# A change to a kernel

A Trainium2 kernel in raw Bass. Each change is traced through the code before it is run; then its result is given, and at the end why.

## The inputs

From the reference program:

~~~python
kernel_name = 'mk_decoder_postln_d1_seqx_r4_22a567'
~~~

The reference program's inputs, by name, type and shape:

~~~text
x: float32 [4, 512, 512]
itok_BxS_13_99985: int32 [4, 512]
ctx_2048: float32 [4, 512, 512]
L0_attn_w_attn: float32 [512, 1536]
L0_attn_b_attn: float32 [1536]
L0_attn_w_proj: float32 [512, 512]
L0_attn_b_proj: float32 [512]
L0_ffn_Wr: float32 [512, 8]
L0_ffn_Wg: float32 [8, 512, 352]
L0_ffn_Wu: float32 [8, 512, 352]
L0_ffn_Wd: float32 [8, 352, 512]
L0_ffn_Sg: float32 [512, 1408]
L0_ffn_Su: float32 [512, 1408]
L0_ffn_Sd: float32 [1408, 512]
L0_ffn_Wsg: float32 [512, 1]
~~~

## The kernel

This version passes the check below. Parts that the changes do not touch are left out, as marked.

~~~python
from contextlib import ExitStack
import numpy as np
import concourse.bass as bass
from concourse import mybir
F32 = mybir.dt.float32
F32R = mybir.dt.float32r
F16 = mybir.dt.float16
BF16 = mybir.dt.bfloat16
I32 = mybir.dt.int32
U32 = mybir.dt.uint32
ALU = mybir.AluOpType
ACT = mybir.ActivationFunctionType
# ... lines 13 to 15 left out
ONE = 1
BELOW_ALL = -1e30
def attention_steps(B, QT, NG):
    def product(kind, *at):
        return [(kind, *at, part) for part in range(3)]
# ... lines 21 to 28 left out
    steps = []
# ... lines 30 to 36 left out
    for s in range(NG):
        b, at = s // 4, s % 4
        fill = []
        if at == 0 and b:
            for i in range(QT):
                fill += product("V", b, i)
        if at == 1:
            turn = [("XT", b + 1, i) for i in range(QT)] if b + 1 < B else []
            out = [product("PR", b - 1, i) for i in range(QT)] if b else [[]] * QT
            fill += turn[:2] + out[0] + out[1] + out[2] + turn[2:] + out[3]
            if b:
                fill += [("LN1", b - 1, i) for i in range(QT)]
        if s == NG - 2:
            fill += [("CW", n) for n in range(5)]
        if s == NG - 1:
            fill += [("CW", n) for n in range(5, 9)]
# ... lines 53 to 62 stand in the diff
                steps += [("M", s)]
        if not head:
            steps += p1[:2] + [("M", s)]
            p1 = p1[2:]
        else:
            p1 = p1[4:]
        if s:
            for n, j in enumerate(order):
                steps += [("PV", s - 1, j)] + p1[n:n + 1] + p2[n:n + 1]
                if n == 1 and at == 3 and b:
                    steps += [("LZ", b)]
            p1, p2 = p1[4:], p2[4:]
        p2 = [x for pair in zip(p1, p2) for x in pair] + p2[len(p1):]
        keep = 0 if len(fill) > 4 or s == NG - 1 else 3
        left = p2[len(p2) - keep:]
        p2 = p2[:len(p2) - keep]
# ... lines 79 to 95 stand in the diff
    steps += [("PV", NG - 1, j) for j in order] + [("NH", 0), ("CW", 9), ("NH", 1)]
    steps += product("PR", b, 0) + product("PR", b, 1) + [("LN1", b, 0)]
    steps += product("PR", b, 2) + [("LN2", b, 0), ("LN1", b, 1), ("ST", b, 0)]
    steps += product("PR", b, 3) + [("LN1", b, 2), ("LN2", b, 1), ("LN1", b, 3), ("ST", b, 1)]
    for i in (2, 3):
        steps += [("LN2", b, i), ("ST", b, i)]
    steps += [("CW", n) for n in range(10, 16)]
    return steps
def attention_phase(nc, sems, acc, store, ident, powm, pos, table, x, w_attn, b_attn, w_proj, b_proj, tokens, ctx_w, sorted_x1, sorted_x2):
    B, T, C = x.shape
    H, D = 16, 32
    KC = C // P
    QT = T // P
    G = H // 4
    NG = B * G
# ... lines 111 to 115 left out
    NT = B * QT
    NS = table.shape[2]
    steps = attention_steps(B, QT, NG)
# ... lines 119 to 127 left out
    hi_order = {}
    for s in steps:
        if s[0] in ("XT", "CW") or (s[0] in ("Q", "K") and s[-1] == 2):
            hi_order[s[:-1] if s[0] in ("Q", "K") else s] = len(hi_order)
# ... lines 132 to 153 left out
    with ExitStack() as ctx:
        def sb(name, shape, dt):
            return ctx.enter_context(nc.sbuf_tensor(f"attn_{name}", shape, dt))
        def sem(name):
            return sems.enter_context(nc.semaphore(f"attn_{name}"))
# ... lines 159 to 220 left out
        w_in = [sem(f"w_in{n}") for n in range(4)]
        wp_in = sem("wp_in")
        z_rest_in = sem("z_rest_in")
        w_hi_done = sem("w_hi_done")
        w_lo_done = sem("w_lo_done")
        bqk_in = sem("bqk_in")
        bias_in = sem("bias_in")
# ... lines 228 to 234 stand in the diff
        hi_done = sem("hi_done")
        stack_in = sem("stack_in")
        s_full = sem("s_full")
        max_done = sem("max_done")
        e_full = sem("e_full")
        exp_done = sem("exp_done")
        mask_done = sem("mask_done")
# ... lines 242 to 245 left out
        yl_done = sem("yl_done")
        zsum_done = sem("zsum_done")
        stats_done = sem("stats_done")
        mv_done = sem("mv_done")
        veps_done = sem("veps_done")
        rstd_done = sem("rstd_done")
        x1_done = sem("x1_done")
# ... lines 253 to 259 stand in the diff
            def load_x(b, i):
                if b > 1:
                    was = ("XT", b - 1, i + 2)
                    sp.wait_ge(sh_full[bank_of[was]], use_of[was] + 1)
                sp.dma_start(x_in[:, i % 2, :], x[b, i * P:(i + 1) * P, :]).then_inc(x_ready[i % 2], 16)
            for n in range(2):
                sp.dma_start(raw[0][:, 2 * n:2 * n + 2, :], w_attn[2 * n * P:(2 * n + 2) * P, 0:C].rearrange("(k p) n -> p k n", p=P)).then_inc(w_in[n], 16)
# ... lines 267 to 272 stand in the diff
            sp.dma_start(bp[:], b_proj.partition_broadcast(P)).then_inc(bias_in, 16)
            sp.wait_ge(w_lo_done, 2)
            sp.dma_start(p_f[:, 0:4, :], w_proj.rearrange("(k p) n -> p k n", p=P)).then_inc(wp_in, 16)
            pieces = [(rows, done, n, min(n + 3, rows.shape[0] // P))
                      for rows, done in ((sorted_x1, clear1_done), (sorted_x2, clear2_done))
                      for n in range(0, rows.shape[0] // P, 3)]
            n_clear1, n_clear2 = (sum(piece[1] is done for piece in pieces) for done in (clear1_done, clear2_done))
# ... lines 280 to 283 left out
            def load_cw(n):
# ... lines 285 to 287 left out
                elif n == 3:
                    was = ("V", B - 1, QT - 1)
                    sp.wait_ge(sh_free[bank_of[was]], use_of[was] + 1)
                else:
                    was = ("XT", B - 1, n + 2) if n < 2 else ("CW", n - 4)
# ... lines 293 to 295 left out
            for s in steps:
                if s[0] in ("Q", "K") and s[-1] == 2:
                    qk, g = "QK".index(s[0]), s[1]
                    sp.wait_ge(sh_free[bank_of[s[:2]]], use_of[s[:2]] + 1)
                    if g >= 3 and qk == 0:
                        sp.wait_ge(e_full, UNITS * (g - 2))
                    dst = (qS, kS)[qk][g % 3]
                    parts = (ch_hi, ch_hi, ch_lo) if qk == 0 else (ch_hi, ch_lo, ch_hi)
                    if qk == 1 and g < 2:
# ... lines 305 to 319 stand in the diff
                    load_cw(s[1] + 4)
            sp.wait_ge(x1_out, 16 * QT * B)
        @block.gpsimd
        def _(pool):
            pool.memset(ident[:], 0.0).then_inc(zero_ready, 1)
            pool.wait_ge(zero_ready, 1)
            pool.affine_select(out=ident[:], in_=ident[:], compare_op=ALU.not_equal, fill=1.0, base=0,
# ... lines 327 to 348 left out
            for n, part in enumerate(kS):
                if n:
                    pool.wait_ge(onehot_done, n)
                pool.tensor_copy(part[AUX:AUX + 4, :, :],
                                 onehot[AUX:AUX + 4, :].unsqueeze(2).broadcast_to([4, 4, T])).then_inc(onehot_done, 1)
            pool.wait_ge(onehot_done, 3)
            for s in steps:
                kind = s[0]
                if kind == "P2":
# ... lines 358 to 361 left out
                    at = blocks[:, 0:1, :] if u < 4 else blocks[:, 0:4:3, :] if u < 8 else blocks[:, 0:4:2, :]
                    pool.affine_select(out=at, in_=at, compare_op=ALU.is_ge, fill=drop, base=0,
                                       pattern=[[0, at.shape[1]], [1, P]], channel_multiplier=-1).then_inc(mask_done, 1)
                elif kind == "YH":
                    g = s[1]
                    pool.wait_ge(yh_done, g + 1)
                    pool.tensor_tensor(yT_lo[:, g % 4, :], y_f, yT_hi[:, g % 4, :].bitcast(F32), ALU.subtract).then_inc(yl_done, 1)
                elif kind == "ZB":
                    b = s[1]
                    if b == 0:
                        pool.wait_ge(bias_in, 32)
                        for i in range(QT):
                            pool.wait_ge(x0_in[i], 16)
# ... lines 375 to 384 left out
                elif kind == "ST":
# ... lines 386 to 391 left out
                    pool.indirect_dma_start(out=sorted_x1, out_offset=bass.IndirectOffsetOnAxis(ap=pos[:, t:t + 1], axis=0),
# ... lines 393 to 398 left out
        def _(pe):
# ... lines 400 to 413 left out
                a, c = ((0, 0), (1, 0), (0, 1))[s[-1]]
                for k in range(KC):
                    last = pe.matmul(out, lhs[a](k), rhs[c](k), start=(s[-1] == 0 and k == 0), stop=(s[-1] == 2 and k == KC - 1))
                give(s, last)
            for s in steps:
                kind = s[0]
                if kind == "XT":
# ... lines 421 to 427 stand in the diff
                    for k in range(KC):
                        last = pe.transpose(out[:, k * P:(k + 1) * P], rows[:, k * P:(k + 1) * P], ident[:])
                    give(s, last)
                elif kind == "CW":
                    n = s[1]
                    out = take(s)
                    pe.wait_ge(*cw_landed(n))
# ... lines 435 to 460 left out
                elif kind == "PR":
                    b, i = s[1:3]
                    t0 = i * P
                    if (b, i, s[-1]) == (B - 1, QT // 2, 0):
                        pe.wait_ge(yl_done, 4 * B + 1)
# ... lines 466 to 523 left out
        def _(act):
# ... lines 525 to 527 left out
            for s in steps:
                kind = s[0]
                if s == ("XT", 0, 0):
                    for n in range(2):
                        act.wait_ge(w_in[n], 16)
                        act.copy(w_hi[:, 2 * n:2 * n + 2, 0:C], raw[0][:, 2 * n:2 * n + 2, :]).then_inc(w_hi_done, 1)
                if s == ("Q", 0, 0):
                    for n in (1, 2):
                        act.wait_ge(w_in[n + 1], 16)
                        act.copy(w_hi[:, :, n * C:(n + 1) * C], raw[n]).then_inc(w_hi_done, 1)
                    act.wait_ge(bqk_in, 16)
                if kind == "XT":
                    i = s[2]
                    act.wait_ge(sh_full[bank_of[s]], use_of[s] + 1)
                    act.copy(xT_hi[:, :, i * P:(i + 1) * P], psT[:, bank_of[s], :].rearrange("p (k t) -> p k t", k=KC)).then_inc(hi_done, 1)
                    if s[1] and i < 2:
                        act.dma_start(x_in[:, i, :], x[s[1], (i + 2) * P:(i + 3) * P, :]).then_inc(x_ready[i], 16)
                elif kind == "CW":
                    e, k = s[1] // KC, s[1] % KC
                    act.wait_ge(sh_full[bank_of[s]], use_of[s] + 1)
                    act.copy(cw_hi[:, e, :, k * P:(k + 1) * P],
                             psT[:, bank_of[s], :].rearrange("p (c n) -> p c n", c=KC)).then_inc(hi_done, 1)
                elif kind in ("Q", "K") and s[-1] == 2:
                    g = s[1]
                    qk = "QK".index(kind)
                    act.wait_ge(sh_full[bank_of[s[:2]]], use_of[s[:2]] + 1)
                    if qk == 0 and g:
# ... lines 555 to 563 stand in the diff
                        act.wait_ge(sh_free[bank_of[s[:2]]], use_of[s[:2]] + 1)
                        for i in range(4):
                            act.dma_start(kS[g % 3][D:2 * D, i, :].bitcast(F32),
                                          ch_lo[i * D:(i + 1) * D, 1, :].bitcast(F32)).then_inc(stack_in, 16)
                    if s == ("K", 0, 2):
                        act.wait_ge(wp_in, 16)
                        act.copy(wp_hi[:], p_f[:, 0:4, :]).then_inc(w_hi_done, 1)
# ... lines 571 to 583 left out
                elif kind == "YH":
# ... lines 585 to 589 left out
                    act.copy(yT_hi[:, g % 4, :], y_f).then_inc(yh_done, 1)
                elif kind == "NH":
                    g, at = NG - 1, slice(s[1] * T // 2, (s[1] + 1) * T // 2)
                    act.wait_ge(norm_done, g + s[1] + 1)
                    act.copy(yT_hi[:, g % 4, at], y_f[:, at]).then_inc(yh_done, 1)
        @block.vector
        def _(dve):
# ... lines 597 to 601 left out
            def full(ap, shape, at):
                return ap.unsqueeze(at).broadcast_to(shape)
            for s in steps:
                kind = s[0]
                if s == ("XT", 0, 0):
                    for n in range(2):
                        part = (slice(None), slice(2 * n, 2 * n + 2), slice(0, C))
                        dve.wait_ge(w_hi_done, n + 1)
                        dve.tensor_tensor(w_lo[part], raw[0][:, 2 * n:2 * n + 2, :], w_hi[part].bitcast(F32), ALU.subtract).then_inc(w_lo_done, 1)
                if s in (("Q", 0, 0), ("K", 0, 0)):
                    n = 1 + "QK".index(s[0])
                    part = (slice(None), slice(None), slice(n * C, (n + 1) * C))
                    dve.wait_ge(w_hi_done, n + 2)
                    dve.tensor_tensor(w_lo[part], raw[n], w_hi[part].bitcast(F32), ALU.subtract).then_inc(w_lo_done, 1)
                if s == ("Q", 0, 0):
                    dve.wait_ge(consts_ready, 4)
                if kind == "XT":
                    i = s[2]
                    dst = (slice(None), slice(None), slice(i * P, (i + 1) * P))
                    dve.wait_ge(hi_done, hi_order[s] + 1)
                    dve.tensor_tensor(xT_lo[dst], psT[:, bank_of[s], :].rearrange("p (k t) -> p k t", k=KC),
                                      xT_hi[dst].bitcast(F32), ALU.subtract).then_inc(sh_free[bank_of[s]], 1)
                elif kind == "CW":
                    e, k = s[1] // KC, s[1] % KC
                    dst = (slice(None), e, slice(None), slice(k * P, (k + 1) * P))
                    dve.wait_ge(hi_done, hi_order[s] + 1)
                    dve.tensor_tensor(cw_lo[dst], psT[:, bank_of[s], :].rearrange("p (c n) -> p c n", c=KC),
                                      cw_hi[dst].bitcast(F32), ALU.subtract).then_inc(sh_free[bank_of[s]], 1)
                elif kind == "RT1":
# ... lines 631 to 636 left out
                    then(dve.tensor_tensor(sel.rearrange("p t e -> p e t"), above[:, 0:E, :], above[:, 1:E + 1, :], ALU.subtract))
# ... lines 638 to 668 left out
                elif kind in ("Q", "K") and s[-1] == 2:
                    g = s[1]
                    qk = "QK".index(kind)
                    if s == ("Q", 0, 2):
                        dve.wait_ge(bqk_in, 16)
                    dve.wait_ge(hi_done, hi_order[s[:2]] + 1)
                    dve.scalar_tensor_tensor(ch_lo[:, qk, :], psT[:, bank_of[s[:2]], :], bqk[:, qk * G + g % 4:qk * G + g % 4 + 1],
                                             ch_hi[:, qk, :].bitcast(F32), ALU.add, ALU.subtract).then_inc(sh_free[bank_of[s[:2]]], 1)
                elif kind == "V" and s[-1] == 2:
# ... lines 678 to 681 left out
                    if s == ("V", 0, 2, 2):
                        dve.wait_ge(w_hi_done, 5)
                        dve.tensor_tensor(wp_lo[:], p_f[:, 0:4, :], wp_hi[:].bitcast(F32), ALU.subtract).then_inc(w_lo_done, 1)
# ... lines 685 to 693 left out
                elif kind == "NORM":
                    g, part = s[1:]
                    if part == 0:
                        dve.wait_ge(pv_done, QT * (g + 1))
                        dve.transpose(flip, psN[:]).then_inc(flip_done, 1)
                    elif part == 1:
# ... lines 700 to 708 left out
                elif kind == "NH":
                    g, half = NG - 1, s[1]
                    at, n = slice(half * T // 2, (half + 1) * T // 2), T // D // 2
                    blocks = flip[:, at].rearrange("p (a d) -> p a d", d=D)
# ... lines 713 to 716 left out
                    dve.transpose(flip[:, at], psN[:, at]).then_inc(flip_done, 1)
# ... lines 718 to 722 left out
                    dve.tensor_tensor(y_f[:, at], psO[:, at], flip[:, at], ALU.mult).then_inc(norm_done, 1)
                    dve.wait_ge(yh_done, g + half + 1)
                    dve.tensor_tensor(yT_lo[:, g % 4, at], y_f[:, at], yT_hi[:, g % 4, at].bitcast(F32), ALU.subtract).then_inc(yl_done, 1)
# ... lines 726 to 739 left out
                elif kind == "LN2":
                    b, i = s[1:]
                    dve.wait_ge(rstd_done, b * QT + i + 1)
                    dve.tensor_scalar(z[:, i, :], z[:, i, :], mv[:, i, 0:1], rstd[:, i:i + 1],
                                      ALU.subtract, ALU.mult).then_inc(x1_done, 1)
# ... lines 745 to 755 left out
def chosen_phase(nc, sems, store, ident, powm, table, C, sorted_x, sorted_y, E):
    KC = C // P
    NS = table.shape[2]
    with ExitStack() as ctx:
        def sb(name, shape, dt):
            return ctx.enter_context(nc.sbuf_tensor(f"chosen_{name}", shape, dt))
        def sem(name):
            return sems.enter_context(nc.semaphore(f"chosen_{name}"))
# ... lines 764 to 800 left out
        def _(sp):
            def load_x(s):
                sp.dma_start(xs[:, s % 4, :], sorted_x[s * P:(s + 1) * P, :]).then_inc(xs_in[s % 4], 16)
            for s in range(4):
                load_x(s)
            for s in range(NS):
                sp.wait_ge(x2_done, s + 1)
                sp.dma_start(sorted_y[s * P:(s + 1) * P, :], z[:, s % 4, :]).then_inc(stored[s % 4], 16)
                if s + 4 < NS:
                    sp.wait_ge(z_done, s + 1)
                    load_x(s + 4)
# ... lines 812 to 817 left out
        def _(pe):
# ... lines 819 to 825 left out
            def weights(s):
                e = pe.value_load(table[0:1, 0, s:s + 1], min_val=0, max_val=E - 1)
                return [lambda k, w=w: w[:, bass.ds(e, 1), k, :].rearrange("p a n -> p (a n)") for w in (w_hi, w_lo)]
# ... lines 829 to 861 left out
        def _(act):
            def high_x(s):
# ... lines 864 to 866 left out
                act.copy(xT_hi[s % 2][:], psX[:, s % 2, :].rearrange("p (k n) -> p k n", k=KC)).then_inc(x_high, 1)
            high_x(0)
            for s in range(NS):
# ... lines 870 to 878 left out
                act.copy(hT_hi[s % 2][:], psH[:, s % 2, :].rearrange("p (k n) -> p k n", k=KC)).then_inc(h_high, 1)
        @block.vector
        def _(dve):
            def low_x(s):
                dve.wait_ge(x_high, s + 1)
                dve.tensor_tensor(xT_lo[s % 2][:], psX[:, s % 2, :].rearrange("p (k n) -> p k n", k=KC),
                                  xT_hi[s % 2][:].bitcast(F32), ALU.subtract).then_inc(x_low, 1)
# ... lines 886 to 899 left out
            def normalise(s):
                dve.wait_ge(rstd_done, s + 1)
                dve.tensor_scalar(z[:, s % 4, :], z[:, s % 4, :], mv[:, s % 2, 0:1], rstd[:, s % 2:s % 2 + 1],
                                  ALU.subtract, ALU.mult).then_inc(x2_done, 1)
            low_x(0)
            for s in range(NS):
# ... lines 906 to 914 left out
                dve.tensor_tensor(hT_lo[s % 2][:], psH[:, s % 2, :].rearrange("p (k n) -> p k n", k=KC),
                                  hT_hi[s % 2][:].bitcast(F32), ALU.subtract).then_inc(h_low, 1)
# ... lines 917 to 921 left out
def routed_phase(nc, sems, ident, powm, acc, x2_in, chosen_pos, chosen_y, chosen_stored, out_dram, sorted_x, sorted_y, router, experts, shared):
    NT, C = acc.shape[1:]
    KC = C // P
    E, F, TOP = experts[0].shape[0], experts[0].shape[2], 2
    FC = -(-F // P)
    rows = [min(P, F - f * P) for f in range(FC)]
    full = F // P
    NS = TOP * NT + E - 1
    CH = shared[0].shape[1] // P
    RW = E + 1
    QN = 512
    NQ = NT * P // QN
    QT = QN // P
    HALF = NQ // 2
    steps = [(q, c) for q in range(NQ) for c in range(CH)]
    PART = HALF * CH
    WG, WD = KC * F, FC * C
    WU = 2 * KC * P
    with ExitStack() as ctx:
        def sb(name, shape, dt):
            return ctx.enter_context(nc.sbuf_tensor(f"routed_{name}", shape, dt))
        def sem(name):
            return sems.enter_context(nc.semaphore(f"routed_{name}"))
        first = sb("first", [P, 2 * KC * HALF * QN], F32R)
        later = sb("later", [P, 2 * KC * HALF * QN], F32R)
        SW, GW = 2 * (WU + C), 2 * WG
        AT = 2 * SW - 2 * GW
        sraw = sb("sraw", [P, 2, WU + C], F32)
        gu_raw = sb("gu_raw", [P, GW], F32)
        held = sb("held", [P, AT + 4 * GW], F32R)
        s_hi, s_lo = (held[:, n * SW:(n + 1) * SW].rearrange("p (b w) -> p b w", b=2) for n in range(2))
        gu_hi, gu_lo = (held[:, AT:].rearrange("p (b h w) -> p b h w", b=2, h=2)[:, :, n, :] for n in range(2))
# ... lines 954 to 958 left out
        x_hi, x_lo = (part[:].rearrange("p b (k n) -> p b k n", k=KC) for part in (h_hi, h_lo))
# ... lines 960 to 963 left out
        pos = [sb(f"pos{k}", [P, NT], U32) for k in range(TOP)]
        coef = [sb(f"coef{k}", [P, NT], F32) for k in range(TOP)]
        gate = sb("gate", [P, NT], F32)
        sel = [sb(f"sel{k}", [P, NT, E], F32) for k in range(TOP)]
# ... lines 968 to 985 left out
        lg = gu_raw[:, 0:NT * RW].rearrange("p (t e) -> p t e", t=NT)
        ex, pr, rank, picked, posf, within, total = (gu_raw[:, 256 + 128 * n:256 + 128 * (n + 1)].rearrange("p (t e) -> p t e", t=NT)
                                                     for n in range(7))
        counted = gu_raw[:, 256 + 128 * 5:256 + 128 * 7]
        pre = gu_raw[:, 1216:1216 + (NT + 1) * E].rearrange("p (t e) -> p t e", e=E)
        more = gu_raw[:, 1408:1408 + E * NT].rearrange("p (e t) -> p e t", e=E)
        before = gu_raw[:, 1536:1536 + E * E].rearrange("p (e f) -> p e f", e=E)
        row, picked1, ntile, ends, base = (gu_raw[:, 1600 + 16 * n:1600 + 16 * (n + 1)] for n in range(5))
        ntile, base, ends = ntile[:, 0:E], base[:, 0:E], ends[:, 0:E + 1]
        some = gu_raw[0:1, 1680:1680 + E]
        iota_s = gu_raw[0:1, 1700:1700 + NS]
        tabf = gu_raw[0:1, 1740:1740 + 3 * NS].rearrange("p (r s) -> p r s", r=3)
        past = gu_raw[0:1, 1860:1860 + NS * (E - 1)].rearrange("p (s e) -> p s e", e=E - 1)
        lgT = gu_raw[0:RW, 2140:2140 + QN]
# ... lines 1000 to 1036 left out
        s_h = sem("s_h")
# ... lines 1038 to 1042 left out
        gu_in = [sem("gate_in"), sem("up_in")]
        gu_high = sem("gu_high")
        gu_low = sem("gu_low")
# ... lines 1046 to 1060 left out
        got_in = [sem(f"got_in{r}") for r in range(4)]
        added = sem("added")
        stats_done = sem("stats_done")
        mv_done = sem("mv_done")
        veps_done = sem("veps_done")
        rstd_done = sem("rstd_done")
        out_done = sem("out_done")
        stored = sem("stored")
        block = ctx.enter_context(nc.Block())
# ... lines 1070 to 1075 stand in the diff
            return eng.value_load(kind[0:1, s:s + 1], min_val=0, max_val=high)
        @block.sync
        def _(sp):
            def load_shared(n):
                c, slot = steps[n][1], n % 2
                for m in range(2):
                    sp.dma_start(sraw[:, slot, m * KC * P:(m + 1) * KC * P].rearrange("p (k n) -> p k n", k=KC),
# ... lines 1083 to 1089 left out
            def load_x(s):
                sp.dma_start(xs[:, s % 3, :], sorted_x[s * P:(s + 1) * P, :]).then_inc(xs_in[s % 3], 16)
            def load_up(s):
                changed, version = entry(sp, t_changed, s, 1), entry(sp, t_version, s, E - 1)
                e = entry(sp, t_expert, s, E - 1)
                with sp.If(changed > 0):
                    sp.wait_ge(gu_low, ONE + version * 2)
                    for m in range(2):
                        sp.dma_start(gu_raw[:, m * WG:(m + 1) * WG].rearrange("p (k f) -> p k f", k=KC),
                                     experts[m][bass.ds(e, 1)].rearrange("a (k p) f -> p (a k) f", p=P)).then_inc(gu_in[m], 16)
            def load_down(s):
                changed, version = entry(sp, t_changed, s, 1), entry(sp, t_version, s, E - 1)
                e = entry(sp, t_expert, s, E - 1)
                with sp.If(changed > 0):
                    sp.wait_ge(wd_low, ONE + version)
                    parts = wdraw[:].rearrange("p (k c) -> p k c", k=FC)
                    sp.dma_start(parts[:, 0:full, :], experts[2][bass.ds(e, 1), 0:full * P, :]
                                 .rearrange("a (k p) c -> p (a k) c", p=P)).then_inc(wdraw_in, 16)
                    sp.dma_start(parts[0:rows[-1], full, :], experts[2][bass.ds(e, 1), full * P:F, :]
# ... lines 1109 to 1122 left out
            for n in range(PART):
                shared_step(n)
                if n == PART - 6:
# ... lines 1126 to 1129 left out
            for q in range(NQ):
                sp.wait_ge(scattered[q], 16 * QT * TOP)
            for s in range(3):
                load_x(s)
# ... lines 1134 to 1136 left out
            for s in range(NS):
                if s + 3 < NS:
                    sp.wait_ge(x_turned, s + 1)
                    load_x(s + 3)
# ... lines 1141 to 1147 left out
            for n in range(PART, len(steps)):
# ... lines 1149 to 1155 left out
        def _(pool):
            for s in (*gu_in, gu_low, wd_low, wdraw_in):
                pool.sem_inc(s, ONE)
            for done, count in chosen_stored:
                pool.wait_ge(done, count)
            for t in range(NT):
                pool.indirect_dma_start(out=acc[:, t, :], out_offset=None, in_=chosen_y,
                                        in_offset=bass.IndirectOffsetOnAxis(ap=chosen_pos[:, t:t + 1], axis=0)).then_inc(x2_in[t if t < QT else QT - 1 + t // QT], 16)
# ... lines 1164 to 1170 left out
            pool.wait_ge(filled, 2)
            pool.affine_select(out=below[:], in_=below[:], compare_op=ALU.is_gt, fill=0.0, base=0,
                               pattern=[[1, P]], channel_multiplier=-1).then_inc(consts, 1)
            pool.affine_select(out=before, in_=before, compare_op=ALU.is_gt, fill=0.0, base=0,
                               pattern=[[1, E], [-1, E]], channel_multiplier=0).then_inc(consts, 1)
            pool.wait_ge(pos_done, TOP)
            pool.memset(wdraw[rows[-1]:P, WD - C:WD], 0.0).then_inc(filled, 2)
# ... lines 1178 to 1183 stand in the diff
            def power(t, n):
                pool.wait_ge(veps_done, n + 1)
                pool.tensor_tensor(rstd[:, t:t + 1], veps[:, t:t + 1], powm[:, 0:1], ALU.pow).then_inc(rstd_done, 1)
            pool.wait_ge(y_stored[0], 16 * ((NS + 1) // 2))
            pool.wait_ge(y_stored[1], 16 * (NS // 2))
            pool.wait_ge(x_turned, NS)
            def gather(t):
                for k in range(TOP):
                    n = t * TOP + k
                    if n >= 4:
                        pool.wait_ge(added, n - 3)
                    pool.indirect_dma_start(out=got[:, n % 4, :], out_offset=None, in_=sorted_y,
                                            in_offset=bass.IndirectOffsetOnAxis(ap=pos[k][:, t:t + 1], axis=0)).then_inc(got_in[n % 4], 16)
# ... lines 1197 to 1202 stand in the diff
                    power(FINAL_AT[n], FINAL_AT[n])
            for t in LAST:
                power(t, t)
        @block.tensor
        def _(pe):
            def turn(t):
                if t < QT:
# ... lines 1210 to 1217 left out
            def moving(q):
                at = (q % HALF) * QN
                return [lambda k, x=x: x[q // HALF][:, k, at:at + QN] for x in (xT_hi, xT_lo)]
# ... lines 1221 to 1234 left out
            def shared_up(n, between=None):
                q, slot = steps[n][0], n % 2
                pe.wait_ge(su_low, n + 1)
                if n >= 2:
                    pe.wait_ge(s_h, n - 1)
                x = moving(q)
                for m, out in ((0, s_gate[slot]), (1, s_up[slot])):
                    if n == COUNT_AT and m == 1:
                        pe.wait_ge(count_read, 1)
                    at = m * KC * P
                    for g, (w, x_part) in enumerate(((s_hi, x[0]), (s_hi, x[1]), (s_lo, x[0]))):
                        for k in range(KC):
                            last = pe.matmul(out, w[:, slot, at + k * P:at + (k + 1) * P], x_part(k),
# ... lines 1248 to 1251 left out
            def shared_down(n, tiles=range(QT)):
# ... lines 1253 to 1256 left out
                for i in tiles:
                    if c == 0 and n >= CH:
                        pe.wait_ge(s_read, (n // CH - 1) * QT + i + 1)
                    if n == 0 and i == 2:
                        pe.wait_ge(logit_read, NQ)
                    if n == 0 and i == 3:
                        pe.wait_ge(lg_done, NQ)
                    h = [held[:, slot, i * P:(i + 1) * P] for held in (h_hi, h_lo)]
                    pe.matmul(s_y[i], h[0], w[0], start=(c == 0), stop=False)
                    pe.matmul(s_y[i], h[0], w[1], start=False, stop=False)
# ... lines 1267 to 1273 stand in the diff
                pe.wait_ge(s_h, COUNT_AT - 1)
                s = sel_b[:].rearrange("p t e -> p (t e)")
                out = s_up[COUNT_AT % 2]
                pe.matmul(out[:, 0:NT * E], below[:], s, start=True, stop=True)
                pe.matmul(out[:, NT * E:2 * NT * E], ones[:], s, start=True, stop=True).then_inc(count_full, 1)
            def turn_x(s):
                pe.wait_ge(xs_in[s % 3], 16 * (s // 3 + 1))
# ... lines 1281 to 1285 left out
            def up(s, b):
# ... lines 1287 to 1289 left out
                x = [lambda k, part=part: part[:, s % 2, k, :] for part in (x_hi, x_lo)]
                for m, out in ((0, t_gate[s % 2]), (1, t_up[s % 2])):
                    if s < 2 and m == 1:
                        pe.wait_ge(s_read, (HALF - 1) * QT + s + 1)
                    w = [lambda k, part=part: part[:, bass.ds(b, 1), m * WG + k * F:m * WG + (k + 1) * F].rearrange("p a n -> p (a n)")
                         for part in (gu_hi, gu_lo)]
# ... lines 1296 to 1306 left out
            def down(s, b):
# ... lines 1308 to 1311 left out
                w = [lambda k, x=x: x[0:rows[k], bass.ds(b, 1), k * C:(k + 1) * C].rearrange("p a n -> p (a n)") for x in (wd_hi, wd_lo)]
# ... lines 1313 to 1331 left out
            for n in range(2, PART):
                if n == COUNT_AT:
# ... lines 1334 to 1337 left out
            shared_down(PART - 1)
# ... lines 1339 to 1349 left out
            shared_up(PART)
            down(NS - 1, was)
            pe.wait_ge(y_copied, NS)
            for n in range(PART + 1, len(steps)):
# ... lines 1354 to 1357 left out
        def _(act):
            def split_up(n):
# ... lines 1360 to 1363 left out
                act.copy(s_hi[:, slot, 0:WU], sraw[:, slot, 0:WU]).then_inc(su_high, 1)
            def split_down(n):
# ... lines 1366 to 1368 left out
                act.copy(s_hi[:, slot, WU:WU + C], sraw[:, slot, WU:WU + C]).then_inc(sd_high, 1)
# ... lines 1370 to 1375 left out
            def high_h(n):
                slot = n % 2
                act.wait_ge(s_h, n + 1)
                if n >= 2:
                    act.wait_ge(s_down, n - 1)
                act.copy(h_hi[:, slot, :], h_f[:, slot, :]).then_inc(s_h_high, 1)
            def shared_step(n):
                if n + 1 < len(steps) and n != PART - 1:
                    split_up(n + 1)
                silu(n)
                high_h(n)
                if n + 1 < len(steps) and n != PART - 1:
                    split_down(n + 1)
            def turn_x(s):
                act.wait_ge(x_turned, s + 1)
# ... lines 1391 to 1402 stand in the diff
                    act.copy(wd_hi[:, bass.ds(b, 1), :].rearrange("p a n -> p (a n)"), wdraw[:]).then_inc(wd_high, 1)
            def split_first(part):
                if part < 2:
                    cols = slice(part * WG, (part + 1) * WG)
                    act.wait_ge(gu_in[part], ONE + 16)
                    act.copy(gu_hi[:, 1, cols], gu_raw[:, cols]).then_inc(gu_high, 1)
                else:
                    act.wait_ge(wdraw_in, ONE + 32)
                    act.copy(wd_hi[:, 1, :], wdraw[:]).then_inc(wd_high, 1)
            def copy_y(s):
# ... lines 1413 to 1415 left out
                act.copy(y_sb[:, s % 2, :], t_y).then_inc(y_copied, 1)
            def turn_hi(t):
                act.wait_ge(turn_full, t + 1)
                at = (t % (HALF * QT)) * P
                act.copy(xT_hi[t // (HALF * QT)][:, :, at:at + P], turned[t % 2].rearrange("p (k n) -> p k n", k=KC)).then_inc(turn_high, 1)
# ... lines 1421 to 1423 left out
            act.copy(wr_hi[:], wr_raw[:]).then_inc(wr_done, 1)
# ... lines 1425 to 1441 left out
            for n in range(2, PART):
                shared_step(n)
                if n == 2:
                    act.wait_ge(shifted, 1)
                    act.activation(ex, ex, ACT.Exp).then_inc(exp_done, 1)
                    act.activation(gate[:], lg[:, :, E], ACT.Exp, scale=-1.0).then_inc(exp_done, 1)
                if FIRST_AT <= n < FIRST_AT + 2:
                    split_first(n - FIRST_AT)
            turn_x(0)
# ... lines 1451 to 1457 stand in the diff
                    act.wait_ge(h_done, s)
                act.activation(t_silu[:], t_gate[s % 2], ACT.Silu).then_inc(silu_done, 1)
                if s + 1 < NS:
                    turn_x(s + 1)
                else:
# ... lines 1463 to 1473 stand in the diff
            copy_y(NS - 1)
            for n in range(PART, len(steps)):
                shared_step(n)
        @block.vector
        def _(dve):
            stage = [0]
            def then(ins):
# ... lines 1481 to 1483 left out
            def bcast(ap, shape, at):
                return ap.unsqueeze(at).broadcast_to(shape)
            def route_softmax():
                whole = [P, NT, E]
                then(dve.tensor_reduce(row, lg[:, :, 0:E], AX, ALU.max))
                dve.tensor_tensor(ex, lg[:, :, 0:E], bcast(row, whole, 2), ALU.subtract).then_inc(shifted, 1)
# ... lines 1490 to 1507 left out
            def route_select():
                dve.tensor_scalar(sel_b[:], rank, float(TOP), None, ALU.is_lt).then_inc(sel_done, 1)
                for k in range(TOP):
# ... lines 1511 to 1520 left out
            def route_places():
# ... lines 1522 to 1531 left out
                for k in range(TOP):
# ... lines 1533 to 1536 left out
            def route_tables():
# ... lines 1538 to 1545 left out
                then(dve.tensor_tensor(table[:, 2, 1:NS], tabf[:, 1, 1:NS], tabf[:, 1, 0:NS - 1], ALU.subtract))
# ... lines 1547 to 1551 left out
            def split_up(n):
                slot = n % 2
                dve.wait_ge(su_high, n + 1)
                dve.tensor_tensor(s_lo[:, slot, 0:WU], sraw[:, slot, 0:WU], s_hi[:, slot, 0:WU].bitcast(F32), ALU.subtract).then_inc(su_low, 1)
            def split_down(n):
                slot = n % 2
                dve.wait_ge(sd_high, n + 1)
                dve.tensor_tensor(s_lo[:, slot, WU:WU + C], sraw[:, slot, WU:WU + C], s_hi[:, slot, WU:WU + C].bitcast(F32),
                                  ALU.subtract).then_inc(sd_low, 1)
            def make_h(n):
                slot = n % 2
                dve.wait_ge(s_silu, n + 1)
                dve.tensor_tensor(h_f[:, slot, :], s_up[slot], h_f[:, slot, :], ALU.mult).then_inc(s_h, 1)
            def low_h(n):
                slot = n % 2
                dve.wait_ge(s_h_high, n + 1)
                dve.tensor_tensor(h_lo[:, slot, :], h_f[:, slot, :], h_hi[:, slot, :].bitcast(F32), ALU.subtract).then_inc(s_h_low, 1)
            def shared_step(n):
                if n + 1 < len(steps) and n != PART - 1:
# ... lines 1571 to 1573 left out
                if n + 1 < len(steps) and n != PART - 1:
                    split_down(n + 1)
            def shared_out(q):
                dve.wait_ge(s_down, (q + 1) * CH)
                for i in range(QT):
                    t = q * QT + i
                    if q < HALF:
                        dve.wait_ge(scattered[q], 16 * QT * TOP)
                    elif (t, q) != (HALF * QT + QT - 1, HALF):
                        dve.wait_ge(added, (t + 1) * TOP)
                    dve.scalar_tensor_tensor(acc[:, t, :], s_y[i], gate[:, t:t + 1], acc[:, t, :], ALU.mult, ALU.add).then_inc(s_read, 1)
            def turn_x(s):
                dve.wait_ge(x_high, s + 1)
                dve.tensor_tensor(x_lo[:, s % 2], t_x[s % 2].rearrange("p (k n) -> p k n", k=KC), x_hi[:, s % 2].bitcast(F32),
                                  ALU.subtract).then_inc(x_low, 1)
            def plan(s):
                return entry(dve, t_changed, s, 1), entry(dve, t_version, s, E - 1), entry(dve, t_slot, s, 1)
            def split_first(part):
                if part < 2:
                    cols = slice(part * WG, (part + 1) * WG)
                    dve.wait_ge(gu_high, part + 1)
                    dve.tensor_tensor(gu_lo[:, 1, cols], gu_raw[:, cols], gu_hi[:, 1, cols].bitcast(F32), ALU.subtract).then_inc(gu_low, 1)
# ... lines 1596 to 1608 stand in the diff
                    dve.tensor_tensor(wd_lo[:, bass.ds(b, 1), :].rearrange("p a n -> p (a n)"), wdraw[:],
                                      wd_hi[:, bass.ds(b, 1), :].rearrange("p a n -> p (a n)").bitcast(F32), ALU.subtract).then_inc(wd_low, 1)
            def routed_add(t):
                for k in range(TOP):
                    n = t * TOP + k
                    dve.wait_ge(got_in[n % 4], 16 * (n // 4 + 1))
                    if k:
# ... lines 1616 to 1626 left out
            def normalise(t):
                dve.wait_ge(rstd_done, t + 1)
                dve.tensor_scalar(acc[:, t, :], acc[:, t, :], mv[:, t, 0:1], rstd[:, t:t + 1], ALU.subtract, ALU.mult).then_inc(out_done, 1)
            def turn_lo(t):
                dve.wait_ge(turn_high, t + 1)
                at = (t % (HALF * QT)) * P
                dst = (slice(None), slice(None), slice(at, at + P))
                half = t // (HALF * QT)
                dve.tensor_tensor(xT_lo[half][dst], turned[t % 2].rearrange("p (k n) -> p k n", k=KC), xT_hi[half][dst].bitcast(F32),
                                  ALU.subtract).then_inc(turn_low, 1)
# ... lines 1637 to 1647 left out
            dve.tensor_tensor(wr_lo[:], wr_raw[:], wr_hi[:].bitcast(F32), ALU.subtract).then_inc(wr_done, 1)
# ... lines 1649 to 1674 left out
            for n in range(2, PART):
# ... lines 1676 to 1690 left out
                elif n == 9:
                    route_tables()
                elif FIRST_AT <= n < FIRST_AT + 2:
                    split_first(n - FIRST_AT)
                if n % CH == 0 and n:
                    shared_out(n // CH - 1)
            turn_x(0)
# ... lines 1698 to 1704 stand in the diff
                    dve.wait_ge(h_turned, s - 1)
                dve.tensor_tensor(t_h[:, s % 2, :], t_up[s % 2], t_silu[:], ALU.mult).then_inc(h_done, 1)
                if s + 1 < NS:
                    turn_x(s + 1)
                else:
# ... lines 1710 to 1719 stand in the diff
            for n in range(PART, len(steps)):
                shared_step(n)
                if n == PART + CH:
                    shared_out(HALF)
                if n in ADD_AT:
                    routed_add(ADD_AT[n])
                if n in FINAL_AT:
                    t = FINAL_AT[n]
                    if t < HALF * QT:
                        dve.wait_ge(added, (t + 1) * TOP)
# ... lines 1730 to 1739 left out
def decoder_kernel(nc, x, itok, ctx_w, w_attn, b_attn, w_proj, b_proj, wr, wg, wu, wd, sg, su, sd, wsg, out):
    B, T, C = x.shape
    NT, E, KC = B * T // P, ctx_w.shape[0], C // P
# ... lines 1743 to 1747 left out
    with ExitStack() as keep, ExitStack() as sems:
# ... lines 1749 to 1752 left out
        x2_in = [sems.enter_context(nc.semaphore(f"x2_in{n}")) for n in range(T // P + B - 1)]
# ... lines 1754 to 1780 left out
~~~

## The check

Each version is built for the chip and then run in the instruction-level simulator with its race detector on. The run must end, and the outputs must be finite and agree with the reference within bounds. A version can fail by a data race, a semaphore race, a deadlock, NaN or inf, wrong values, a read of memory that it has not written, or a refusal by the build. The simulator fills memory that was never written with NaN and refuses most reads of bytes that still belong to an earlier tile.

## Change 1, to the kernel above

~~~diff
--- before.py
+++ after.py
@@ -53,10 +53,7 @@
         head = product("Q", s + 2) + product("K", s + 2) if s + 2 < NG else []
         p1 = [("P1", s + 1, u) for u in range(10)] if s + 1 < NG else []
         p2 = [("P2", s, u) for u in range(10)]
-        late = at == 1 and b > 0
         norm = [("NORM", s - 1, n) for n in range(3)] if s else []
-        if norm and not late:
-            norm += [("YH", s - 1)]
         for n, one in enumerate(head):
             steps += [one] + left[n:n + 1] + (p1[n - 2:n - 1] if n >= 2 else [])
             if n == 3:
@@ -79,17 +76,16 @@
         slots = []
         for m, one in enumerate(p2):
             one = [one] + norm[m:m + 1]
-            if m == 1 and at == 2 and b:
-                one += [("LN2", b - 1, i) for i in range(QT)]
-            if m == 2 and at == 2 and b:
-                one += [("ST", b - 1, i) for i in range(QT)]
             if m in (6, 9) and s == 0:
                 one += [("RT2", 1 + m // 9)]
             slots += [one]
         slots[-1] += norm[len(p2):]
         steps += spread(slots, fill)
-        if late:
+        if s:
             steps += [("YH", s - 1)]
+        if at == 2 and b:
+            for i in range(QT):
+                steps += [("LN2", b - 1, i), ("ST", b - 1, i)]
         if at == 3:
             steps += [("ZB", b)]
     b = B - 1
@@ -228,7 +224,7 @@
         cw_in = [sem("cw_in2"), sem("cw_in3")]
         x_ready = [sem("x_ready0"), sem("x_ready1")]
         z_in = sem("z_in")
-        x0_in = [x_ready[0], x_ready[1], z_rest_in, z_rest_in]
+        x0_in = [sem("x0_in0"), sem("x0_in1"), z_rest_in, z_rest_in]
         zb_done = sem("zb_done")
         sh_full = [sem("sh_full0"), sem("sh_full1")]
         sh_free = [sem("sh_free0"), sem("sh_free1")]
@@ -253,7 +249,7 @@
         x1_out = sem("x1_out")
         cw_rows = [x_in[:, 0, :], x_in[:, 1, :], zero[:], bv[:]]
         def cw_landed(n):
-            return (x_ready[n % 4], 16 * (2 * (B - 1) + 2 + n // 4)) if n % 4 < 2 else (cw_in[n % 4 - 2], 16 * (n // 4 + 1))
+            return (x_ready[n % 4], 16 * (2 * (B - 1) + 1 + n // 4)) if n % 4 < 2 else (cw_in[n % 4 - 2], 16 * (n // 4 + 1))
         block = ctx.enter_context(nc.Block())
         @block.sync
         def _(sp):
@@ -267,6 +263,8 @@
             for i in range(2):
                 sp.dma_start(z[:, i, :], x[0, i * P:(i + 1) * P, :]).then_inc(x0_in[i], 16)
             sp.dma_start(z[:, 2:4, :], x[0, 2 * P:4 * P, :].rearrange("(t p) c -> p t c", p=P)).then_inc(x0_in[2], 16)
+            for i in range(2):
+                load_x(1, i)
             for n in (1, 2):
                 sp.dma_start(raw[n], w_attn[:, n * C:(n + 1) * C].rearrange("(k p) n -> p k n", p=P)).then_inc(w_in[n + 1], 16)
             sp.dma_start(bv[:], b_attn[2 * C:3 * C].partition_broadcast(P)).then_inc(bias_in, 16)
@@ -305,15 +303,17 @@
                         continue
                     for r, part in enumerate(parts):
                         for i in range(4):
+                            if (qk, g, r) == (1, 2, 1):
+                                continue
                             sp.dma_start(dst[r * D:(r + 1) * D, i, :].bitcast(F32),
                                          part[i * D:(i + 1) * D, qk, :].bitcast(F32)).then_inc(stack_in, 16)
-                    if qk == 1 and g % 4 == 2 and g // 4 + 1 < B:
+                    if qk == 1 and g % 4 == 2 and 1 < g // 4 + 1 < B:
                         load_x(g // 4 + 1, 0)
                         load_x(g // 4 + 1, 1)
                     if (qk, g) == (1, NG - 1):
                         for n in range(4):
                             load_cw(n)
-                    if g >= 2:
+                    if g >= 3:
                         for _ in range(min(2, len(pieces))):
                             clear()
                 if s[0] == "CW" and s[1] + 4 < E * KC:
@@ -421,7 +421,7 @@
                     b, i = s[1:]
                     out = take(s)
                     if b:
-                        pe.wait_ge(x_ready[i % 2], 16 * (2 * (b - 1) + i // 2 + 2))
+                        pe.wait_ge(x_ready[i % 2], 16 * (2 * (b - 1) + i // 2 + 1))
                     else:
                         pe.wait_ge(x0_in[i], 16)
                     rows = x_in[:, i % 2, :] if b else z[:, i, :]
@@ -555,9 +555,10 @@
                         act.wait_ge(stack_in, STACK * g)
                     act.activation(ch_hi[:, qk, :], psT[:, bank_of[s[:2]], :], ACT.Identity,
                                    bias=bqk[:, qk * G + g % 4:qk * G + g % 4 + 1]).then_inc(hi_done, 1)
-                    if qk == 1 and g < 2:
-                        act.wait_ge(hi_done, hi_order[s[:2]] + 1)
-                        for r in (0, 2):
+                    if qk == 1 and g < 3:
+                        if g < 2:
+                            act.wait_ge(hi_done, hi_order[s[:2]] + 1)
+                        for r in (0, 2) if g < 2 else ():
                             for i in range(4):
                                 act.dma_start(kS[g % 3][r * D:(r + 1) * D, i, :].bitcast(F32),
                                               ch_hi[i * D:(i + 1) * D, 1, :].bitcast(F32)).then_inc(stack_in, 16)
@@ -1070,6 +1071,7 @@
         FINAL_AT = {PART + t: t for t in range(HALF * QT)}
         FINAL_AT.update({PART + CH + 1 + i: HALF * QT + i for i in range(QT)})
         FIRST_AT = PART - 4
+        COUNT_AT = 8
         ADD_AT = {PART + t: t for t in range(NT)}
         LAST = [(NQ - 1) * QT + i for i in range(QT)]
         def entry(eng, kind, s, high):
@@ -1178,6 +1180,7 @@
             for n, landed in enumerate(x2_in):
                 pool.wait_ge(landed, 16 if n < QT else 16 * QT)
             for t in range(NT):
+                pool.wait_ge(s_h, COUNT_AT + 2 + t // 2)
                 for k in range(TOP):
                     pool.indirect_dma_start(out=sorted_x, out_offset=bass.IndirectOffsetOnAxis(ap=pos[k][:, t:t + 1], axis=0),
                                             in_=acc[:, t, :], in_offset=None).then_inc(scattered[t // QT], 16)
@@ -1197,6 +1200,10 @@
             gather(0)
             gather(1)
             for n in range(PART, len(steps)):
+                if n == PART + NT:
+                    for r in range(4):
+                        pool.wait_ge(got_in[r], 16 * (TOP * NT // 4))
+                    pool.drain()
                 if n in ADD_AT and ADD_AT[n] + 2 < NT:
                     gather(ADD_AT[n] + 2)
                 if n in FINAL_AT:
@@ -1267,7 +1274,6 @@
                     last = pe.matmul(s_y[i], h[1], w[0], start=False, stop=(c == CH - 1))
                 if QT - 1 in tiles:
                     last.then_inc(s_down, 1)
-            COUNT_AT = 8
             def counts():
                 pe.wait_ge(consts, 5)
                 pe.wait_ge(sel_done, 1)
@@ -1391,12 +1397,11 @@
                 act.copy(x_hi[:, s % 2], t_x[s % 2].rearrange("p (k n) -> p k n", k=KC)).then_inc(x_high, 1)
             def plan(s):
                 return entry(act, t_changed, s, 1), entry(act, t_version, s, E - 1), entry(act, t_slot, s, 1)
-            def split_gu(changed, version, b):
+            def split_gu(m, changed, version, b):
                 with act.If(changed > 0):
-                    for m in range(2):
-                        part = slice(m * WG, (m + 1) * WG)
-                        act.wait_ge(gu_in[m], ONE + version * 16 + 16)
-                        act.copy(gu_hi[:, bass.ds(b, 1), part].rearrange("p a n -> p (a n)"), gu_raw[:, part]).then_inc(gu_high, 1)
+                    part = slice(m * WG, (m + 1) * WG)
+                    act.wait_ge(gu_in[m], ONE + version * 16 + 16)
+                    act.copy(gu_hi[:, bass.ds(b, 1), part].rearrange("p a n -> p (a n)"), gu_raw[:, part]).then_inc(gu_high, 1)
             def split_w(changed, version, b):
                 with act.If(changed > 0):
                     act.wait_ge(wdraw_in, ONE + version * 32 + 32)
@@ -1451,7 +1456,8 @@
             split_first(2)
             plans = [plan(1)]
             act.wait_ge(s_down, PART)
-            split_gu(*plans[0])
+            for m in range(2):
+                split_gu(m, *plans[0])
             for s in range(NS):
                 act.wait_ge(up_full, s + 1)
                 if s:
@@ -1463,11 +1469,13 @@
                     split_up(PART)
                 if s + 2 < NS:
                     plans.append(plan(s + 2))
-                    split_gu(*plans[1])
+                    split_gu(0, *plans[1])
                 if s:
                     copy_y(s - 1)
                 act.wait_ge(h_turned, s + 1)
                 act.copy(hT_hi[:, s % 2], t_hT[:, 0:FC * P].rearrange("p (k n) -> p k n", k=FC)).then_inc(h_high, 1)
+                if s + 2 < NS:
+                    split_gu(1, *plans[1])
                 if s + 1 < NS:
                     split_w(*plans.pop(0))
             split_down(PART)
@@ -1596,13 +1604,12 @@
                 else:
                     dve.wait_ge(wd_high, 1)
                     dve.tensor_tensor(wd_lo[:, 1, :], wdraw[:], wd_hi[:, 1, :].bitcast(F32), ALU.subtract).then_inc(wd_low, 1)
-            def split_gu(changed, version, b):
+            def split_gu(m, changed, version, b):
                 with dve.If(changed > 0):
-                    for m in range(2):
-                        part = slice(m * WG, (m + 1) * WG)
-                        dve.wait_ge(gu_high, version * 2 + m + 1)
-                        dve.tensor_tensor(gu_lo[:, bass.ds(b, 1), part].rearrange("p a n -> p (a n)"), gu_raw[:, part],
-                                          gu_hi[:, bass.ds(b, 1), part].rearrange("p a n -> p (a n)").bitcast(F32), ALU.subtract).then_inc(gu_low, 1)
+                    part = slice(m * WG, (m + 1) * WG)
+                    dve.wait_ge(gu_high, version * 2 + m + 1)
+                    dve.tensor_tensor(gu_lo[:, bass.ds(b, 1), part].rearrange("p a n -> p (a n)"), gu_raw[:, part],
+                                      gu_hi[:, bass.ds(b, 1), part].rearrange("p a n -> p (a n)").bitcast(F32), ALU.subtract).then_inc(gu_low, 1)
             def split_w(changed, version, b):
                 with dve.If(changed > 0):
                     dve.wait_ge(wd_high, version + 1)
@@ -1698,7 +1705,8 @@
             shared_out(HALF - 1)
             split_first(2)
             plans = [plan(1)]
-            split_gu(*plans[0])
+            for m in range(2):
+                split_gu(m, *plans[0])
             for s in range(NS):
                 dve.wait_ge(silu_done, s + 1)
                 if s >= 2:
@@ -1710,10 +1718,12 @@
                     split_up(PART)
                 if s + 2 < NS:
                     plans.append(plan(s + 2))
-                    split_gu(*plans[1])
+                    split_gu(0, *plans[1])
                 dve.wait_ge(h_high, s + 1)
                 dve.tensor_tensor(hT_lo[:, s % 2], t_hT[:, 0:FC * P].rearrange("p (k n) -> p k n", k=FC),
                                   hT_hi[:, s % 2].bitcast(F32), ALU.subtract).then_inc(h_low, 1)
+                if s + 2 < NS:
+                    split_gu(1, *plans[1])
                 if s + 1 < NS:
                     split_w(*plans.pop(0))
             split_down(PART)
~~~

### Trace

Step 1. The hunks in order.
- Steps list: YH(s-1) moves from the norm list to the end of every step with s>0. LN2/ST(b-1) move from slots 1 and 2 of the at==2 step to its end, interleaved.
- `x0_in[0..1]` become two new semaphores; they were `x_ready`.
- `cw_landed` and the PE wait for XT drop by 16.
- SP: `load_x(1, i)` goes early; the loads at K(g) now need `1 < g // 4 + 1`.
- SP skips (K, g=2, r=1); ACT issues it from `ch_lo` into `kS[2][D:2D]`.
- Clears start at g>=3.
- `COUNT_AT` moves to phase scope. Pool waits on `s_h` before each scatter.
- Pool gets `got_in` waits and `drain()` at n == PART+NT.
- `split_gu` takes m on ACT and DVE; m=1 moves behind the hT copy or subtract.

Step 2. Sizes. G = 4 and KC = 4. CW runs 0..15, so the context phase has E = 4. QT = 4. `ADD_AT` spans NT; with NQ = NT/4 and `x2_in[t if t < QT else QT - 1 + t // QT]` against T//P+B-1 entries, NT = 4B. By `x: float32 [4, 512, 512]`, B = 4 (NG = 16, NT = 16), and it fits seven 128-wide scratch arrays at E = 8.

Step 3. `x_ready` counts. x_ready[0] now gets load_x(1,0) = 16, then ACT's load of row tile 2 = 32, load_x(2,0) = 48, ACT = 64, and 96 after b=3. PE waits `16 * (2 * (b - 1) + i // 2 + 1)`: (1,0) 16, (1,2) 32, (2,0) 48, (3,2) 96. CW 0 waits 16*(6+1) = 112, the seventh increment; CW 4 waits 128. All agree. The K-side loads fire at g=6 (b=2) and g=10 (b=3); g=2 is excluded and g=14 gives 4, not < 4. No batch loads twice.

Step 4. Can two increments of x_ready be in flight together? ACT's load follows `sh_full` of XT(1,0), which needed 16. load_x(2,0) waits `sh_full` for XT(1,2), which needed 32. So each increment is ordered behind the wait on the one before. z loads use their own semaphores, and both PE and the pool's ZB wait 16 on `x0_in[i]`, so every z reader is covered.

Step 5. Is x_in free at the start? load_x(1, i) has no wait, as `b > 1` is false. The allocation lies in left-out lines, so an alias cannot be ruled out; no printed line touches x_in before XT(1,*).

Step 6. The split stack DMA at g=2. SP sends Q 12, K r=0 and r=2 8, ACT 4: 24 DMAs as for any g. ACT waits `sh_free[bank_of[s[:2]]], use_of + 1`, the increment on DVE's write of ch_lo, so the source is complete. Destination kS[2] is in its first use, rows 32..63, apart from the AUX rows. Could Q(3)'s increments fill in for ACT's late four? ACT's Q(3) activation sits behind `act.wait_ge(stack_in, STACK * g)` with g=3, and SP's Q(3) DMAs need DVE's low part, which needs that activation. Q(3)'s increments therefore come after the full count. The same wait protects ch_lo from being overwritten. DVE's K(2) subtract needs only ACT's earlier hi_done, so ACT's new block on sh_free ends.

Step 7. YH moved. YH(4b-1) is emitted at the end of step 4b, and PR(b-1) stands in step 4b+1: producer still first. YH(4b), which overwrites slot 0 of yT, remains after that step's PR. NORM(s), the next writer of y_f, stands in step s+1, after YH(s-1) at the end of step s. YH(NG-2) ends step NG-1, before NH. Every engine walks one list, so a wait on an earlier step cannot close a cycle.

Step 8. LN2/ST moved. LN1(b-1) is in step at==1, LN2 and ST end step at==2, and LZ(b) comes in the PV loop of at==3, ZB after it. Each z reuse keeps its place behind ST. On DVE the LN2 order is unchanged and `rstd_done, b * QT + i + 1` refers to earlier pool work. hi_order involves only XT, CW, Q and K, whose relative order is kept.

Step 9. Clears. With chosen NS = 19 there are 7 pieces, with routed NS = 39 there are 13: 20 pieces, two per call, ten calls from Q(3) on, finished at g=7. ST(0) is in step 6, and SP's clears need no ST. The pieces are gone before load_cw at g=15 reuses zero.

Step 10. Does the `s_h` wait deadlock with shared_out? DVE calls shared_out(0) at n == CH, after make_h(CH), with s_h = CH+1. It waits scattered[0], which needs t=0..3, whose waits are 10, 10, 11, 11. CH >= 10 is therefore required; CH = 8 would hang. What is CH? shared_out(HALF) at PART+CH runs before routed_add(CH), so adds 0..CH-1 are done. It waits `added, (t + 1) * TOP` for t=8,9,10 and exempts only t=11. Waiting for t=10 requires CH-1 >= 10, since DVE alone raises `added`. Thus CH >= 11 with B=4, and s_h is at least 12. After the loop s_h = PART >= 22, above the last wait 10+7 = 17. `COUNT_AT` is defined before the pool uses it. Printed pool work after the scatters feeds no earlier shared step.

Step 11. Pool tail. PART+16 is below PART+2*CH >= PART+22. The last gather, t=15, is at n=PART+13. 32 gathers over 4 slots give 8 each, 128 = `16 * (TOP * NT // 4)`. The wait is met exactly, and drain has only pool work behind it.

Step 12. split_gu. At ACT s=0: plans = [1,2]; m=0 for 2, hT(0), m=1 for 2, then split_w pops 1. At s=NS-2 nothing is appended and pop takes NS-1. DVE has the same order: gu_high counts version*2+1, then +2. ACT's m=1 follows h_turned(s+1), which needs up(s) and DVE's h, not the weights of s+2. SP refills gu_raw only after `gu_low, ONE + version * 2`, both halves. The slot overwritten was last read by up(s) at latest, closed by `up_full, s + 1`. A hang needs PE to issue up(s+2) before turning h(s); that PE loop is left out, though double-buffered t_gate and one t_silu make such an order unlikely.

Step 13. Weighing. No printed line gives a fault. The riskiest new access is ACT's ch_lo DMA into kS[2], closed by the sh_free wait and by `stack_in, STACK * g`. The riskiest new wait is s_h, closed by CH >= 11. What remains is x_in's unseen allocation and the hidden PE loop. The forecast is a pass.

Verdict before the run: it passes the check (chance of passing: 82 in 100).

### Result

The version passed the check.

## Why change 1 passed

A near version failed with a semaphore race:

~~~text
SemaphoreRace: PE (I-1060) waits for semaphore $129 attn_x_ready0 >= 16, which can be met by SP (I-54) (incremented it to 16) and also by SP (I-57) (incremented it to 32): on hardware the wait may pass after either.
~~~

From that version to this one:

~~~diff
--- before.py
+++ after.py
@@ -225,5 +225,5 @@
         x_ready = [sem("x_ready0"), sem("x_ready1")]
         z_in = sem("z_in")
-        x0_in = [x_ready[0], x_ready[1], z_rest_in, z_rest_in]
+        x0_in = [sem("x0_in0"), sem("x0_in1"), z_rest_in, z_rest_in]
         zb_done = sem("zb_done")
         sh_full = [sem("sh_full0"), sem("sh_full1")]
@@ -250,5 +250,5 @@
         cw_rows = [x_in[:, 0, :], x_in[:, 1, :], zero[:], bv[:]]
         def cw_landed(n):
-            return (x_ready[n % 4], 16 * (2 * (B - 1) + 2 + n // 4)) if n % 4 < 2 else (cw_in[n % 4 - 2], 16 * (n // 4 + 1))
+            return (x_ready[n % 4], 16 * (2 * (B - 1) + 1 + n // 4)) if n % 4 < 2 else (cw_in[n % 4 - 2], 16 * (n // 4 + 1))
         block = ctx.enter_context(nc.Block())
         @block.sync
@@ -422,5 +422,5 @@
                     out = take(s)
                     if b:
-                        pe.wait_ge(x_ready[i % 2], 16 * (2 * (b - 1) + i // 2 + 2))
+                        pe.wait_ge(x_ready[i % 2], 16 * (2 * (b - 1) + i // 2 + 1))
                     else:
                         pe.wait_ge(x0_in[i], 16)
~~~

The easiest place to break is the early `load_x(1, i)`. Since `b > 1` is false it has no wait, so its DMA can be in flight together with the two loads into `z[:, i, :]`. Separate semaphores keep this right: `x0_in = [sem("x0_in0"), sem("x0_in1"), z_rest_in, z_rest_in]`.

In the near version both loads raised `x_ready[i]`. The message shows a PE wait for `attn_x_ready0 >= 16` that I-54 and I-57 can each meet. These are likely the z load and `load_x(1, 0)`, and the wait likely that of XT(0,0). The printed issue order z0, z1, z rest, x1 fits the gap of three.

The deciding rule is in the message. The DMA page gives the same hazard: two DMAs in flight on one semaphore can fill each other's count.

With the z increments gone, each count drops by 16: XT(1,0) waits 16, XT(1,2) 32 and, for B = 4, CW 0 waits 112. Later increments stay ordered, because each refill follows `sh_full` of the transpose that waited for the previous load.

The kernel before the change shared the semaphore too, but issued `load_x(1, ...)` only at K(2). That came behind `sh_free` waits on Q/K products, whose inputs came from transposes that had already waited for 16.

The trace in hindsight. The forecast was right. Steps 3 and 4 decided it: they recount `x_ready` and note that "z loads use their own semaphores", which is exactly what the near version lacked.

Steps 2, 9, 10 and 11, and the figures in step 3 for b = 3, g = 14 and CW, rest on B = 4, the first dimension of x. Step 10 also takes "DVE alone raises `added`" although the increment is in left-out lines. Step 5 left a possible alias of x_in open, and step 12 left PE's routed loop open and called a bad order "unlikely". The pass settles for the checker that neither breaks this run. It settles nothing about the chip.

To carry over. When a DMA is moved ahead of the waits that used to separate it from an earlier DMA, check whether both raise the same semaphore; if they are split onto separate semaphores, recount every wait on the old one.
